# A change to a kernel

A Trainium2 kernel in raw Bass. Each change is traced through the code before it is run; then its result is given, and at the end why.

## The inputs

The reference program's inputs, by name, type and shape:

~~~text
x: float32 [2, 256, 256]
ctx_2048: float32 [2, 512, 256]
L0_attn_W_q: float32 [256, 256]
L0_attn_W_kv: float32 [256, 256]
L0_attn_W_o: float32 [256, 256]
L0_xattn_wq: float32 [256, 2048]
L0_xattn_wk: float32 [256, 512]
L0_xattn_wv: float32 [256, 512]
L0_xattn_wo: float32 [2048, 256]
L0_xattn_wk_ctx: float32 [256, 512]
L0_xattn_wv_ctx: float32 [256, 512]
L0_xattn_q_norm_w: float32 [128]
L0_xattn_k_norm_w: float32 [128]
L0_ffn_w_gate: float32 [1024, 256]
L0_ffn_w_up: float32 [1024, 256]
L0_ffn_w_down: float32 [256, 1024]
~~~

## The kernel

This version passes the check below. Parts that the changes do not touch are left out, as marked.

~~~python
from contextlib import ExitStack
import concourse.bass as bass
from concourse import mybir
F32 = mybir.dt.float32
F32R = mybir.dt.float32r
F16 = mybir.dt.float16
BF16 = mybir.dt.bfloat16
F8 = mybir.dt.float8e4
U32 = mybir.dt.uint32
I32 = mybir.dt.int32
ALU = mybir.AluOpType
ACT = mybir.ActivationFunctionType
AX = mybir.AxisListType
P = 128
B, L, D, T = 2, 256, 256, 512
SH, SD = 16, 16
NH, NKV, HD = 16, 4, 128
REP = NH // NKV
F = 1024
MXB = 32
TT = B * L // P
KD = D // P
# ... lines 23 to 30 stand in the diff
LIMIT = 60.0
CTX0, WKC, WVC, CTX1, WK, WV, WQ, WO, FFN = 0, 1, 2, 3, 4, 5, 6, 10, 14
CHUNKS = 20
RING = 3
ACT_SPLITS = 4
ITEMS = B * CT + TT
# ... lines 37 to 55 left out
def decoder_layer(nc, a, out):
    with ExitStack() as ctx:
        def sb(name, shape, dt):
            return ctx.enter_context(nc.sbuf_tensor(name, shape, dt))
        def sem(name):
            return ctx.enter_context(nc.semaphore(name))
# ... lines 62 to 68 stand in the diff
        small = sb("small", [P, 352], F32)
        shift = small[:, 0:1]
        bound = small[:, 1:4]
        minus_half = small[:, 4:36]
        norm_a = small[:, 36:164].rearrange("p (t c) -> p t c", t=TT)
        rms = small[:, 164:196].rearrange("p (i c) -> p i c", i=4)
# ... lines 75 to 88 stand in the diff
        w_down_t = sb("w_down_t", [P, F // P, D], BF16)
# ... lines 90 to 114 stand in the diff
        spec = scratch[:, 3072:5120].rearrange("p (t n) -> p t n", t=TT)
        w_ot = scratch[:, 5120:5632].rearrange("p (t n) -> p t n", t=KD)
        dft = scratch[:, 5632:5760]
        idft = scratch[:, 5760:6528].rearrange("p (t j n) -> p t j n", t=KD, j=3)
        m_out = scratch[:, 6528:7296].rearrange("p (j n) -> p j n", j=3)
        tri = scratch[:, 7296:7424]
        square = scratch[:, 7424:7936]
# ... lines 122 to 154 stand in the diff
        block = ctx.enter_context(nc.Block())
        def ring_arrived(eng, c):
            eng.wait_ge(ring_in[c % RING], 16 * (c // RING + 1))
        def chunk_source(c):
            if c in (CTX0, CTX1):
                b = 0 if c == CTX0 else 1
# ... lines 161 to 174 left out
        def _(sp):
            sp.dma_start(w_in[:, 0], a["w_q"].rearrange("(t p) i -> p t i", p=P)).then_inc(S["d_w_in"], 16)
            sp.dma_start(w_in[:, 1], a["w_kv"].rearrange("(t p) i -> p t i", p=P)).then_inc(S["d_w_in"], 16)
            for c in range(CHUNKS):
                if c >= RING:
                    prev = c - RING
                    if prev < FFN:
                        sp.wait_ge(S["split_low"], prev + 1)
                    else:
                        sp.wait_ge(S["w_quantised"], prev - FFN + 1)
                src = chunk_source(c)
                sp.dma_start(ring[:, c % RING].rearrange("p (k n) -> p k n", k=src.shape[1]), src)\
                    .then_inc(ring_in[c % RING], 16)
            for tt in range(TT):
                sp.wait_ge(S["y_done"], tt + 1)
                sp.dma_start(out.rearrange("(t p) n -> p t n", p=P)[:, tt, :], result[:, tt, :]).then_inc(S["d_out"], 16)
            sp.wait_ge(S["d_out"], 16 * TT)
        @block.gpsimd
# ... lines 193 to 198 stand in the diff
                i = ln[0]
                ln[0] += 1
                var = mean_var[:, i % 2, 1:2]
                pool.wait_ge(S["ln_stats"], i + 1)
                pool.tensor_scalar(var, var, LN_EPS, None, ALU.add).then_inc(S["ln_var"], 1)
                pool.wait_ge(S["ln_var"], i + 1)
                pool.tensor_tensor(var, var, minus_half[:, 0:1], ALU.pow).then_inc(S["ln_inv"], 1)
            def rms_inverse(i, slot, k):
                pool.wait_ge(S[k + "_sum"], i + 1)
                pool.tensor_scalar(rms[:, slot, 0:4], rms_in[:, slot, :], 1.0 / HD, RMS_EPS * WSCALE ** 2,
                                   ALU.mult, ALU.add).then_inc(S[k + "_var"], 1)
# ... lines 210 to 212 left out
            def scale_heads(i, slot, k, buf, roped):
                rms_inverse(i, slot, k)
                pool.wait_ge(S[k + "_roped"], i + 1)
                if roped:
                    pool.tensor_tensor(rot_a[:, buf], rot_a[:, buf], rot_b[:], ALU.add).then_inc(S[k + "_added"], 1)
# ... lines 218 to 222 left out
            for what, i in order:
                if what == "split" and i >= ACT_SPLITS:
                    ring_arrived(pool, i)
                    pool.tensor_scalar(pair[:, i, 0], ring[:, i % RING], WSCALE, 0.0, ALU.mult, ALU.add)\
                        .then_inc(S["split_high_p"], 1)
                elif what == "unit":
                    pool.wait_ge(S["norm_sum"], i + 1)
                    pool.tensor_tensor(norm_a[:, i], norm_a[:, i], minus_half, ALU.pow).then_inc(S["norm_inv"], 1)
                elif what == "norm":
                    ln_inverse()
                elif what == "kv_scale":
                    _, _, seq, _ = item_place(i)
                    scale_heads(i, i % 2, "k", i % 2, i - B * CT + 1 if seq else 0)
            def q_half(j):
                scale_heads(j, 2 + j % 2, "q", j % 2, j + 1)
            q_half(0)
            q_half(1)
# ... lines 240 to 267 stand in the diff
        def _(act):
            act.dma_start(table[:], a["table"]).then_inc(S["d_table"], 16)
            act.dma_start(rope_in, a["rope"]).then_inc(S["d_table"], 16)
            act.dma_start(dft, a["dft"]).then_inc(S["d_dft"], 16)
            act.dma_start(xt, a["x_t"].rearrange("(k p) n -> p k n", p=P)).then_inc(S["d_xt"], 16)
            act.dma_start(w_ot, a["w_ot"].rearrange("(t p) n -> p t n", p=P)).then_inc(S["d_w_ot"], 16)
# ... lines 274 to 276 left out
            def take_projection(i, k, bank, buf):
                act.wait_ge(S[k + "_projected"], i + 1)
                act.copy(rot_in[:, buf], bank)
                act.activation(rot_b[:], bank, ACT.Square).then_inc(S[k + "_out"], 1)
            for what, i in order:
                if what == "combine":
                    for s in range(4):
                        act.wait_ge(S["combined"], s + 1)
                        dst = (w_spec[:, 0], w_spec[:, 1], m_out[:, 0:2].rearrange("p j n -> p (j n)"), m_out[:, 2])[s]
                        act.copy(dst, ps[:, 6 + s % 2, 0:dst.shape[-1]]).then_inc(S["combine_out"], 1)
                elif what == "split" and i < ACT_SPLITS:
                    ring_arrived(act, i)
                    act.activation(pair[:, i, 0], ring[:, i % RING], ACT.Copy,
                                   scale=1.0 if i in (CTX0, CTX1) else WSCALE).then_inc(S["split_high"], 1)
                elif what == "project":
# ... lines 292 to 295 left out
                    act.activation(square, ps[:, 6 + i % 2], ACT.Square).then_inc(S["spec_out"], 1)
                elif what == "spectrum_turn":
# ... lines 298 to 300 left out
                    act.copy(prod_t[:, i % 2].rearrange("p j n -> p (j n)"), ps[:, 6 + i % 2, 0:384])\
                        .then_inc(S["spec_turn_out"], 1)
                elif what == "kv_project":
                    b, kt, _, _ = item_place(i)
                    if i >= 1:
                        act.wait_ge(S["k_scaled"], i)
# ... lines 307 to 316 stand in the diff
                    act.copy(kt_h[:, b, :, kt * P:(kt + 1) * P], ps[:, 4 + i % 2].rearrange("p (g n) -> p g n", g=NKV))\
                        .then_inc(S["k_high"], 1)
                elif what == "x1_turn":
                    act.wait_ge(S["x1_turned"], i + 1)
                    act.copy(x1_pair[:, 0, :, i * P:(i + 1) * P], ps[:, 6 + i % 2, 0:256].rearrange("p (k n) -> p k n", k=KD))\
                        .then_inc(S["x1_high"], 1)
            def q_take(j):
                if j >= 1:
                    act.wait_ge(S["q_scaled"], j)
                else:
# ... lines 327 to 369 stand in the diff
                else:
                    act.copy(w_down_t[:, :, (f - 4) * P:(f - 3) * P], src.rearrange("p (k n) -> p k n", k=F // P))\
# ... lines 372 to 391 stand in the diff
                act.copy(xq_t.rearrange("p k n -> p (k n)"), half16(ps[:, 6])[:, 0:256]).then_inc(S["xq_out"], 1)
                act.wait_ge(S["gate_up_done"], tt + 1)
                if tt >= 1:
                    act.wait_ge(S["gated"], tt)
                act.activation(silu, ps[:, 0:2].rearrange("p c n -> p (c n)"), ACT.Silu).then_inc(S["silu_done"], 1)
                act.wait_ge(S["iq_turned"], tt + 1)
                act.copy(iq_t.rearrange("p k n -> p (k n)"), half16(ps[:, 4])).then_inc(S["iq_out"], 1)
        @block.vector
        def _(dve):
            count = {}
            def step(ins, name):
                count[name] = count.get(name, 0) + 1
                ins.then_inc(S[name], 1)
                dve.wait_ge(S[name], count[name])
            dve.wait_ge(S["d_table"], 32)
            swapped = [w.rearrange("p (c d) -> p c d", c=2)[:, ::-1, :] for w in (wqn, wkn)]
            for m, w in enumerate((wqn, wkn)):
                straight = w.rearrange("p (c d) -> p c d", c=2)
                for half in range(2):
                    dst = [rope[:, 2 * m + s, half * P:(half + 1) * P].rearrange("p (c d) -> p c d", c=2) for s in (0, 1)]
                    dve.tensor_tensor(dst[0], cos_t[:, half], straight, ALU.mult)
# ... lines 413 to 427 stand in the diff
                else:
                    dve.wait_ge(S["split_high_p"], high)
                dve.scalar_tensor_tensor(out=dst, in0=ring[:, c % RING], scalar=scale, in1=h,
                                         op0=ALU.mult, op1=ALU.subtract).then_inc(S["split_low"], 1)
            ln = [0]
            def layer_norm(src, bank, dst, y, done):
# ... lines 434 to 441 left out
                dve.wait_ge(S["ln_inv"], i + 1)
# ... lines 443 to 446 left out
            def rotate(i, k, slot, buf, table_row, half):
# ... lines 448 to 450 left out
                src = heads(rot_in[:, buf])
# ... lines 452 to 464 left out
            for what, i in order:
# ... lines 466 to 513 left out
                elif what == "kv_turn":
                    b, kt, _, _ = item_place(i)
                    dve.wait_ge(S["k_high"], i + 1)
                    dve.tensor_tensor(kt_l[:, b, :, kt * P:(kt + 1) * P], ps[:, 4 + i % 2].rearrange("p (g n) -> p g n", g=NKV),
                                      kt_h[:, b, :, kt * P:(kt + 1) * P], ALU.subtract).then_inc(S["k_low"], 1)
            def q_rotate(j):
                if j >= 2:
                    dve.wait_ge(S["q_turned"], j - 1)
                else:
                    dve.wait_ge(S["k_turned"], ITEMS)
                rotate(j, "q", 2 + j % 2, j % 2, 0, j % 2)
            def q_low(j):
                n, half = j // 2, j % 2
                dve.wait_ge(S["q_high"], j + 1)
# ... lines 528 to 569 stand in the diff
                if n % NKV:
                    dve.wait_ge(S["attn_added"], n)
                res = x1[:, 2 * b:2 * b + 2].rearrange("p t n -> p (t n)")
                dve.scalar_tensor_tensor(out=res, in0=ps[:, 7], scalar=WSCALE ** -2, in1=res, op0=ALU.mult, op1=ALU.add)\
                    .then_inc(S["attn_added"], 1)
# ... lines 575 to 585 left out
            def quantise_weight(f, part):
                c = FFN + f
                y = ring[:, c % RING]
                name = "mx_step"
                if part == 0:
                    ring_arrived(dve, c)
                    block_exponents(y, 32, name, 2, 0.25)
                    step(dve.tensor_tensor(blocks(y), blocks(y), per_block(block_inv, 32), ALU.mult), name)
                elif part == 1:
                    if f >= 1:
                        dve.wait_ge(S["ffn_turned"], f)
                    step(dve.tensor_scalar(w_unit[:].bitcast(U32), y.bitcast(U32), EXPONENT, None, ALU.bitwise_and), name)
                    step(dve.tensor_scalar(w_unit[:], w_unit[:], 1.0, 1.5 * 2.0 ** 22, ALU.max, ALU.mult), name)
                elif part == 2:
                    step(dve.tensor_tensor(y, y, w_unit[:], ALU.add), name)
                    step(dve.tensor_tensor(y, y, w_unit[:], ALU.subtract), name)
                else:
                    step(dve.tensor_scalar(y, y, 6.0, -6.0, ALU.min, ALU.max), name)
                    dve.tensor_tensor(blocks(w_quant), blocks(y), per_block(block_scale, 32), ALU.mult)\
                        .then_inc(S["w_quantised"], 1)
            def quantise_activation(src, n, dst, done):
                nb, name = n // MXB, "x_quant_step"
                block_exponents(src, nb, name, -4, 16.0)
                step(dve.tensor_tensor(blocks(y8[:, 0:n]), blocks(src), per_block(block_inv, nb), ALU.mult, saturate=False), name)
                step(dve.tensor_scalar(clipped[:, 0:n], y8[:, 0:n], 7.5 / 64, -7.5 / 64, ALU.min, ALU.max), name)
                dve.tensor_tensor(blocks(dst), blocks(clipped[:, 0:n]), per_block(block_scale, nb), ALU.mult)\
                    .then_inc(S[done], 1)
# ... lines 613 to 653 stand in the diff
            for tt in range(TT):
                if tt % 2 == 0:
                    dve.wait_ge(S["attn_added"], (tt // 2 + 1) * NKV)
                layer_norm(x1[:, tt], None, x_tok[:, tt], None, "normed")
                dve.wait_ge(S["normed"], TT + tt + 1)
                if tt >= 1:
                    dve.wait_ge(S["iq_turned"], tt)
                quantise_activation(x_tok[:, tt], D, xq, "x_quantised")
                dve.wait_ge(S["silu_done"], tt + 1)
                if tt >= 1:
                    dve.wait_ge(S["i_quantised"], tt)
                step(dve.tensor_tensor(inter, silu, ps[:, 2:4].rearrange("p c n -> p (c n)"), ALU.mult), "gated")
                dve.wait_ge(S["xq_turned"], tt + 1)
                quantise_activation(inter, F, iq, "i_quantised")
                dve.wait_ge(S["down_done"], tt + 1)
                layer_norm(x_tok[:, tt], ps[:, 5, 0:256], result[:, tt], y_tail[:, tt % 2], "y_done")
        @block.tensor
        def _(pe):
            free = {6: None, 7: None}
            def take(bank):
                if free[bank] is not None:
                    pe.wait_ge(S[free[bank][0]], free[bank][1])
            def three(dst, lhs, rhs, start, stop):
                pe.matmul(dst, lhs[0], rhs[0], start=start, stop=False)
                pe.matmul(dst, lhs[0], rhs[1], start=False, stop=False)
                return pe.matmul(dst, lhs[1], rhs[0], start=False, stop=stop)
            def chunk(slot, k):
                return [pair[:, slot, s, k * W:(k + 1) * W] for s in (0, 1)]
            for what, i in order:
# ... lines 683 to 701 left out
                elif what == "project":
                    bank = 6 + i % 2
# ... lines 704 to 710 left out
                elif what == "cumsum":
                    bank = 6 + i
# ... lines 713 to 720 left out
                elif what == "spectrum_turn":
                    bank, half = 6 + i % 2, i % 2
# ... lines 723 to 728 left out
                elif what == "attn_out":
                    bank = 6 + i % 2
# ... lines 731 to 737 left out
                elif what == "x1_turn":
                    bank = 6 + i % 2
# ... lines 740 to 745 left out
                elif what == "kv_project":
# ... lines 747 to 749 left out
                    slots = (WK, WV) if seq else (WKC, WVC)
# ... lines 751 to 753 left out
                    for m, name in enumerate(("k_projected", "v_projected")):
                        if m == 1 and i >= 2:
                            pe.wait_ge(S["v_out"], i - 1)
                        for k in range(KD):
                            if seq:
                                t0 = (2 * b + half) * P
# ... lines 760 to 764 left out
                elif what == "kv_turn":
                    if i >= 2:
                        pe.wait_ge(S["k_low"], i - 1)
                    pe.wait_ge(S["k_scaled"], i + 1)
                    for g in range(NKV):
                        last = pe.transpose(ps[:, 4 + i % 2, g * P:(g + 1) * P], rot_a[:, i % 2, g * P:(g + 1) * P], ident)
                    last.then_inc(S["k_turned"], 1)
# ... lines 772 to 784 stand in the diff
                for h in range(REP):
                    last = pe.transpose(ps[:, 6, h * P:(h + 1) * P], rot_a[:, j % 2, h * P:(h + 1) * P], ident)
# ... lines 787 to 842 stand in the diff
                pe.wait_ge(S["o_low"], n + 1)
                pe.wait_ge(S["split_low"], WO + g + 1)
                for qb in range(2):
# ... lines 846 to 890 stand in the diff
                take(6)
                for k in range(KD):
                    last = pe.transpose(half16(ps[:, 6])[:, k * P:(k + 1) * P], iq[:, k * P:(k + 1) * P], ident_b[:])
                last.then_inc(S["xq_turned"], 1)
                free[6] = ("xq_out", tt + 1)
# ... lines 896 to 902 stand in the diff
                    for k in range(KD):
                        last = pe.matmul(ps[:, c], xq_t[:, k], w_gate_up_t[:, k, c * W:(c + 1) * W], start=(k == 0), stop=(k == KD - 1))
# ... lines 905 to 911 stand in the diff
                pe.wait_ge(S["iq_out"], tt + 1)
                if tt >= 1:
                    pe.wait_ge(S["y_done"], tt)
                for k in range(F // P):
                    last = pe.matmul(ps[:, 5, 0:256], iq_t[:, k], w_down_t[:, k], start=(k == 0), stop=(k == F // P - 1))
                last.then_inc(S["down_done"], 1)
def _tables(np):
    i = np.arange(P)
    ident = np.eye(P, dtype=np.float32)
    causal = np.where(i[:, None] > i[None, :], np.float32(-1e30), np.float32(0)).astype(np.float32)
# ... lines 922 to 940 left out
def kernel(**inputs):
# ... lines 942 to 945 left out
    ident, rope, dft, idft, tri = _tables(np)
# ... lines 947 to 962 left out
~~~

## The check

Each version is built for the chip and then run in the instruction-level simulator with its race detector on. The run must end, and the outputs must be finite and agree with the reference within bounds. A version can fail by a data race, a semaphore race, a deadlock, NaN or inf, wrong values, a read of memory that it has not written, or a refusal by the build. The simulator fills memory that was never written with NaN and refuses most reads of bytes that still belong to an earlier tile.

## Change 1, to the kernel above

~~~diff
--- before.py
+++ after.py
@@ -23,8 +23,11 @@
 CT = T // P
 KT = CT + L // P
 NG = B * NKV
-UNITS = NG * KT
 W = 512
+UNITS = [(kt, qb) for kt in range(KT) for qb in range(2) if kt < KT - 1 or qb == 1]
+NU = len(UNITS)
+PBUF, SBANKS, LAG = 4, 3, 2
+VW = HD + 1
 WSCALE = 256.0
 RMS_EPS, LN_EPS = 1e-6, 1e-5
 EXPONENT = 0x7F800000
@@ -62,7 +65,6 @@
         table = sb("table", [P, 3 * P], F32)
         ident, wqn, wkn = (table[:, m * P:(m + 1) * P] for m in range(3))
         ones = sb("ones", [P, P], F32)
-        ones_r = sb("ones_r", [P, P], F32R)
         ident_b = sb("ident_b", [P, P], BF16)
         causal_b = sb("causal_b", [P, P], BF16)
         rope = sb("rope", [P, 4, 256], F32)
@@ -75,14 +77,12 @@
         stats = small[:, 196:208].rearrange("p (i c) -> p i c", i=2)
         mean_var = small[:, 208:212].rearrange("p (i c) -> p i c", i=2)
         rowsum = small[:, 212:220]
-        rowsum_l = small[:, 220:228]
         block_max = small[:, 228:260]
         block_inv = small[:, 260:292]
         block_scale = small[:, 292:324]
         rms_in = small[:, 324:340].rearrange("p (i c) -> p i c", i=4)
-        rowsum_r = sb("rowsum_r", [P, 2, 8], F32R)
         ring = sb("ring", [P, RING, 1024], F32)
-        pair = sb("pair", [P, 10, 2, 1024], F16)
+        pair = sb("pair", [P, FFN, 2, 1024], F16)
         x_tok = sb("x_tok", [P, TT, D], F32)
         x1 = sb("x1", [P, TT, D], F32)
         x1_pair = sb("x1_pair", [P, 2, KD, B * L], F16)
@@ -90,25 +90,20 @@
         w_gate_up_t = pair[:, 4:6].rearrange("p s c n -> p (s c n)").bitcast(BF16).rearrange("p (k n) -> p k n", k=KD)
         kt_h = sb("kt_h", [P, B, NKV, KT * P], F16)
         kt_l = sb("kt_l", [P, B, NKV, KT * P], F16)
-        v_raw = sb("v_raw", [P, B * KT, NKV * HD], F32)
-        rope_in = v_raw[:, B * KT - 2:].rearrange("p t n -> p (t n)")[:, 0:640]
+        values_in = sb("values_in", [P, B * KT, NKV, VW], F32)
+        rot_in = sb("rot_in", [P, 2, W], F32)
+        rot_a = sb("rot_a", [P, 2, W], F32)
+        rot_b = sb("rot_b", [P, W], F32)
+        o_pair = sb("o_pair", [P, 2, 1024], F16)
+        scratch = sb("scratch", [P, 10752], F32)
+        tail = scratch[:, 5120:10752]
+        p_f = scratch[:, 0:PBUF * W].rearrange("p (i n) -> p i n", i=PBUF)
+        o_tok = scratch[:, 2048:3072].rearrange("p (q h d) -> p q h d", q=2, h=REP)
+        qt = scratch[:, 3072:5120].bitcast(F16).rearrange("p (i c n) -> p i c n", i=2, c=2)
+        rope_in = scratch[:, 8192:8832]
         causal = rope_in[:, 0:P]
         cos_t = rope_in[:, 128:384].rearrange("p (h c d) -> p h c d", h=2, c=2)
         sin_t = rope_in[:, 384:640].rearrange("p (h c d) -> p h c d", h=2, c=2)
-        v_h = sb("v_h", [P, 2, KT, HD], F32R)
-        v_l = sb("v_l", [P, 2, KT, HD], F32R)
-        rot_in = sb("rot_in", [P, 2, W], F32)
-        rot_a = sb("rot_a", [P, 2, W], F32)
-        rot_b = sb("rot_b", [P, W], F32)
-        p_h = sb("p_h", [P, 2, 1024], F32R)
-        p_l = sb("p_l", [P, 2, 1024], F32R)
-        o_pair = sb("o_pair", [P, 2, 1024], F16)
-        diag = sb("diag", [P, 2, 4, P], F32R)
-        scratch = sb("scratch", [P, 8192], F32)
-        p_f = scratch[:, 0:3072].rearrange("p (i n) -> p i n", i=3)
-        acc = scratch[:, 3072:5120].rearrange("p (i n) -> p i n", i=2)
-        o_raw = scratch[:, 5120:6144]
-        qt = scratch[:, 6144:8192].bitcast(F16).rearrange("p (i c n) -> p i c n", i=2, c=2)
         w_in = scratch[:, 0:1024].rearrange("p (m t i) -> p m t i", m=2, t=KD)
         xt = scratch[:, 1024:2048].rearrange("p (k n) -> p k n", k=KD)
         w_spec = scratch[:, 2048:3072].rearrange("p (k n) -> p k n", k=KD)
@@ -122,33 +117,37 @@
         prod = scratch[:, 0:1024].rearrange("p (h n) -> p h n", h=2)
         prod_t = scratch[:, 1024:1792].rearrange("p (i j n) -> p i j n", i=2, j=3)
         y_ln = scratch[:, 7424:7936].rearrange("p (i n) -> p i n", i=2)
-        silu = scratch[:, 0:1024]
-        inter = scratch[:, 1024:2048]
-        y8 = scratch[:, 2048:2304].bitcast(F8)
-        clipped = scratch[:, 2304:2816].bitcast(BF16)
-        iq = scratch[:, 2816:3328].bitcast(BF16)
-        xq_t = scratch[:, 3328:3456].bitcast(BF16).rearrange("p (k n) -> p k n", k=KD)
-        iq_t = scratch[:, 3456:3968].bitcast(BF16).rearrange("p (k n) -> p k n", k=F // P)
-        result = scratch[:, 3968:4992].rearrange("p (t n) -> p t n", t=TT)
-        y_tail = scratch[:, 4992:5504].rearrange("p (i n) -> p i n", i=2)
+        silu = tail[:, 0:1024]
+        inter = tail[:, 1024:2048]
+        y8 = tail[:, 2048:2304].bitcast(F8)
+        clipped = tail[:, 2304:2816].bitcast(BF16)
+        iq = tail[:, 2816:3328].bitcast(BF16)
+        xq_t = tail[:, 3328:3456].bitcast(BF16).rearrange("p (k n) -> p k n", k=KD)
+        iq_t = tail[:, 3456:3968].bitcast(BF16).rearrange("p (k n) -> p k n", k=F // P)
+        result = tail[:, 3968:4992].rearrange("p (t n) -> p t n", t=TT)
+        y_tail = tail[:, 4992:5504].rearrange("p (i n) -> p i n", i=2)
         w_unit = sb("w_unit", [P, 1024], F32)
         w_quant = w_unit[:, 0:512].bitcast(BF16)
         ps = ctx.enter_context(nc.psum_tensor("ps", [P, 8, W], F32))
         def scores_bank(u):
-            return ps[:, 2 * (u % 2):2 * (u % 2) + 2, :]
-        o_banks = ps[:, 4:6, :]
+            return ps[:, u % SBANKS]
+        def o_place(qb, h):
+            return (3 + qb, h) if h < 3 else (5, qb)
+        def o_slots(bank):
+            slots = 3 if bank < 5 else 2
+            return ps[:, bank, 0:slots * VW].rearrange("p (c e) -> p c e", c=slots)
         def half16(bank):
             return bank.bitcast(BF16)
         S = {n: sem(n) for n in (
             "d_table d_w_in d_xt d_dft d_w_ot d_idft_tri d_x d_out "
-            "combine_out spec_out spec_turn_out k_out v_out k_high x1_high split_high exp_done p_high "
-            "q_out q_high o_out o_high ffn_turn_out silu_done xq_out iq_out "
+            "combine_out spec_out spec_turn_out k_out v_out k_high x1_high split_high exp_done "
+            "q_out q_high o_high ffn_turn_out silu_done xq_out iq_out "
             "consts const_step split_low norm_sum unit_done product_step product_done residual ln_stats ln_step normed "
-            "k_sum k_roped k_low x1_low p_low q_sum q_roped q_low v_split recip recip_h recip_l diag_done "
-            "normalised o_low attn_added mx_step w_quantised x_quant_step x_quantised gated i_quantised y_done "
-            "pool_consts split_high_p norm_inv ln_var ln_inv k_var k_inv k_added k_scaled q_var q_inv q_added q_scaled summed "
+            "k_sum k_roped k_low x1_low q_sum q_roped q_low recip drained "
+            "o_low attn_added mx_step w_quantised x_quant_step x_quantised gated i_quantised y_done "
+            "pool_consts split_high_p norm_inv ln_var ln_inv k_var k_inv k_added k_scaled q_var q_inv q_added q_scaled "
             "combined projected cumsummed spec_turned attn_out_done k_projected v_projected k_turned x1_turned "
-            "scored pv_done q_projected q_turned row_summed spread wo_done ffn_turned xq_turned gate_up_done iq_turned down_done"
+            "scored pv_done q_projected q_turned o_turned wo_done ffn_turned xq_turned gate_up_done iq_turned down_done"
         ).split()}
         ring_in = [sem(f"ring_in{i}") for i in range(RING)]
         order = prologue_order()
@@ -193,6 +192,7 @@
         def _(pool):
             pool.memset(ones[:], 1.0).then_inc(S["pool_consts"], 1)
             pool.memset(minus_half, -0.5).then_inc(S["pool_consts"], 1)
+            pool.memset(values_in[:, :, :, HD:VW], 1.0).then_inc(S["pool_consts"], 1)
             pool.wait_ge(S["pool_consts"], 2)
             ln = [0]
             def ln_inverse():
@@ -240,28 +240,15 @@
             def wo_high(g):
                 c = WO + g
                 ring_arrived(pool, c)
-                pool.tensor_scalar(pair[:, c - WO, 0], ring[:, c % RING], WSCALE, 0.0, ALU.mult, ALU.add)\
+                pool.tensor_scalar(pair[:, c, 0], ring[:, c % RING], WSCALE, 0.0, ALU.mult, ALU.add)\
                     .then_inc(S["split_high_p"], 1)
-            def add_probs(n, kt):
-                u = n * KT + kt
-                a_n = acc[:, n % 2]
-                pool.wait_ge(S["exp_done"], u + 1)
-                if kt == 1:
-                    if n >= 2:
-                        pool.wait_ge(S["row_summed"], n - 1)
-                    pool.tensor_tensor(a_n, p_f[:, (u - 1) % 3], p_f[:, u % 3], ALU.add).then_inc(S["summed"], 1)
-                else:
-                    pool.wait_ge(S["summed"], n * (KT - 1) + kt - 1)
-                    lo = W if kt == KT - 1 else 0
-                    pool.tensor_tensor(a_n[:, lo:], a_n[:, lo:], p_f[:, u % 3, lo:], ALU.add).then_inc(S["summed"], 1)
             for n in range(NG):
-                for kt in range(KT):
-                    if kt >= 1:
-                        add_probs(n, kt)
-                    if n + 1 < NG and kt in (1, 2):
-                        q_half(2 * (n + 1) + kt - 1)
-                    if n == 0 and kt in (2, 3, 4, 5):
-                        wo_high(kt - 2)
+                if n + 1 < NG:
+                    q_half(2 * (n + 1))
+                    q_half(2 * (n + 1) + 1)
+                if n == 0:
+                    for g in range(NKV):
+                        wo_high(g)
             for tt in range(2 * TT):
                 ln_inverse()
         @block.scalar
@@ -307,10 +294,9 @@
                     if i >= 2:
                         act.wait_ge(S["k_roped"], i - 1)
                     take_projection(i, "k", ps[:, i % 2], i % 2)
-                    if i == 0:
-                        act.wait_ge(S["consts"], 1)
                     act.wait_ge(S["v_projected"], i + 1)
-                    act.copy(v_raw[:, b * KT + kt], ps[:, 2 + i % 2]).then_inc(S["v_out"], 1)
+                    act.copy(values_in[:, b * KT + kt, :, 0:HD], ps[:, 2 + i % 2].rearrange("p (g d) -> p g d", g=NKV))\
+                        .then_inc(S["v_out"], 1)
                 elif what == "kv_turn":
                     b, kt, _, _ = item_place(i)
                     act.wait_ge(S["k_turned"], i + 1)
@@ -327,43 +313,30 @@
                     act.wait_ge(S["k_scaled"], ITEMS)
                 if j >= 2:
                     act.wait_ge(S["q_roped"], j - 1)
-                take_projection(j, "q", ps[:, 6], j % 2)
+                take_projection(j, "q", ps[:, 6 + j % 2], j % 2)
             def q_high(j):
                 n, half = j // 2, j % 2
                 act.wait_ge(S["q_turned"], j + 1)
                 if n >= 2:
-                    act.wait_ge(S["scored"], (n - 1) * KT)
+                    act.wait_ge(S["scored"], (n - 1) * NU)
                 act.copy(qt[:, n % 2, 0, half * W:(half + 1) * W], ps[:, 6]).then_inc(S["q_high"], 1)
             for j in range(2):
                 q_take(j)
                 q_high(j)
             def probs(u):
-                kt = u % KT
-                lo = W if kt == KT - 1 else 0
                 act.wait_ge(S["scored"], u + 1)
-                if u >= 3:
-                    m = u - 3
-                    act.wait_ge(S["summed"], (m // KT) * (KT - 1) + max(m % KT, 1))
-                    act.wait_ge(S["p_low"], m + 1)
-                act.activation(p_f[:, u % 3, lo:], scores_bank(u).rearrange("p c n -> p (c n)")[:, lo:], ACT.Exp,
-                               bias=shift, scale=HD ** -0.5).then_inc(S["exp_done"], 1)
-                act.wait_ge(S["exp_done"], u + 1)
-                if u >= 2:
-                    act.wait_ge(S["pv_done"], u - 1)
-                act.copy(p_h[:, u % 2, lo:], p_f[:, u % 3, lo:]).then_inc(S["p_high"], 1)
-            def o_take(n):
-                act.wait_ge(S["pv_done"], (n + 1) * KT)
-                if n >= 1:
-                    act.wait_ge(S["o_low"], n)
-                act.copy(o_raw, o_banks.rearrange("p c n -> p (c n)")).then_inc(S["o_out"], 1)
+                if u >= PBUF:
+                    act.wait_ge(S["pv_done"], u - PBUF + 1)
+                act.activation(p_f[:, u % PBUF], scores_bank(u), ACT.Exp, bias=shift, scale=HD ** -0.5)\
+                    .then_inc(S["exp_done"], 1)
             def o_high(n):
-                act.wait_ge(S["normalised"], 2 * (n + 1))
+                act.wait_ge(S["o_turned"], n + 1)
                 if n >= 1:
                     act.wait_ge(S["wo_done"], n)
-                act.copy(o_pair[:, 0], o_raw).then_inc(S["o_high"], 1)
+                act.copy(o_pair[:, 0], ps[:, 6:8].rearrange("p c n -> p (c n)")).then_inc(S["o_high"], 1)
             def ffn_take(f):
                 act.wait_ge(S["ffn_turned"], f + 1)
-                src = half16(ps[:, 6])
+                src = half16(ps[:, 7])
                 if f < 4:
                     act.copy(w_gate_up_t[:, :, f * W:(f + 1) * W], src.rearrange("p (k n) -> p k n", k=KD))\
                         .then_inc(S["ffn_turn_out"], 1)
@@ -372,20 +345,16 @@
                         .then_inc(S["ffn_turn_out"], 1)
             act.wait_ge(S["consts"], 1)
             for n in range(NG):
-                for kt in range(KT):
-                    u = n * KT + kt
-                    probs(u)
-                    if n + 1 < NG and kt in (0, 1):
-                        q_take(2 * (n + 1) + kt)
-                    if n >= 1 and kt == 1:
-                        o_take(n - 1)
-                    if kt == 2 and 1 <= n <= 6:
+                for t in range(NU):
+                    probs(n * NU + t)
+                    if n + 1 < NG and t in (2, 3):
+                        q_take(2 * (n + 1) + t - 2)
+                    if n >= 1 and t == 5:
+                        o_high(n - 1)
+                    if n + 1 < NG and t in (7, 9):
+                        q_high(2 * (n + 1) + (t - 7) // 2)
+                    if 1 <= n <= 6 and t == 0:
                         ffn_take(n - 1)
-                    if n + 1 < NG and kt in (3, 4):
-                        q_high(2 * (n + 1) + kt - 3)
-                    if n >= 1 and kt == 5:
-                        o_high(n - 1)
-            o_take(NG - 1)
             o_high(NG - 1)
             for tt in range(TT):
                 act.wait_ge(S["xq_turned"], tt + 1)
@@ -413,15 +382,12 @@
                     dve.tensor_tensor(dst[1], sin_t[:, half], swapped[m], ALU.mult)
                 dve.tensor_reduce(bound[:, m:m + 1], w, AX.X, ALU.max, apply_absolute_value=True)
             dve.tensor_copy(ident_b[:], ident)
-            dve.tensor_copy(causal_b[:], causal)
-            dve.wait_ge(S["pool_consts"], 1)
-            step(dve.tensor_copy(ones_r[:], ones[:]), "const_step")
+            step(dve.tensor_copy(causal_b[:], causal), "const_step")
             step(dve.tensor_tensor(bound[:, 2:3], bound[:, 0:1], bound[:, 1:2], ALU.mult), "const_step")
             step(dve.tensor_scalar(bound[:, 2:3], bound[:, 2:3], -(HD ** 0.5), LIMIT, ALU.mult, ALU.add), "const_step")
             dve.tensor_scalar(shift, bound[:, 2:3], 0.0, None, ALU.min).then_inc(S["consts"], 1)
             def split_low(c, high, scale):
-                dst = pair[:, c if c < WO else c - WO, 1]
-                h = pair[:, c if c < WO else c - WO, 0]
+                dst, h = pair[:, c, 1], pair[:, c, 0]
                 ring_arrived(dve, c)
                 if c < ACT_SPLITS:
                     dve.wait_ge(S["split_high"], high)
@@ -528,42 +494,22 @@
                 cols = slice(half * W, (half + 1) * W)
                 dve.tensor_tensor(qt[:, n % 2, 1, cols], ps[:, 6], qt[:, n % 2, 0, cols], ALU.subtract)\
                     .then_inc(S["q_low"], 1)
-            def v_split(n):
-                b, g = divmod(n, NKV)
-                if n >= 2:
-                    dve.wait_ge(S["pv_done"], (n - 1) * KT)
-                else:
-                    dve.wait_ge(S["v_out"], ITEMS)
-                src = v_raw[:, b * KT:(b + 1) * KT, g * HD:(g + 1) * HD]
-                step(dve.tensor_copy(v_h[:, n % 2], src), "v_split")
-                dve.tensor_tensor(v_l[:, n % 2], src, v_h[:, n % 2].bitcast(F32), ALU.subtract).then_inc(S["v_split"], 1)
-                count["v_split"] += 1
-            def p_low(u):
-                lo = W if u % KT == KT - 1 else 0
-                dve.wait_ge(S["p_high"], u + 1)
-                dve.tensor_tensor(p_l[:, u % 2, lo:], p_f[:, u % 3, lo:], p_h[:, u % 2, lo:].bitcast(F32), ALU.subtract)\
-                    .then_inc(S["p_low"], 1)
-            def reciprocals(n):
-                dve.wait_ge(S["row_summed"], n + 1)
-                step(dve.reciprocal(rowsum, ps[:, 7, 0:8]), "recip")
-                step(dve.tensor_copy(rowsum_r[:, 0], rowsum), "recip_h")
-                step(dve.tensor_tensor(rowsum_r[:, 1], rowsum, rowsum_r[:, 0].bitcast(F32), ALU.subtract), "recip_l")
-            def make_diag(n, qb):
-                i = 2 * n + qb
-                if i >= 1:
-                    dve.wait_ge(S["spread"], i)
-                for part in range(2):
-                    r = rowsum_r[:, part, 4 * qb:4 * qb + 4].bitcast(F32).unsqueeze(2).broadcast_to([P, 4, P])
-                    last = dve.tensor_tensor(diag[:, part], ident.unsqueeze(1).broadcast_to([P, 4, P]), r, ALU.mult)
-                last.then_inc(S["diag_done"], 1)
-            def normalise(n, qb):
-                dve.wait_ge(S["spread"], 2 * n + qb + 1)
-                dve.wait_ge(S["o_out"], n + 1)
-                cols = slice(qb * W, (qb + 1) * W)
-                dve.tensor_tensor(o_raw[:, cols], ps[:, 7], o_raw[:, cols], ALU.mult).then_inc(S["normalised"], 1)
+            def drain(n):
+                dve.wait_ge(S["pv_done"], (n + 1) * NU)
+                if n >= 1:
+                    dve.wait_ge(S["o_turned"], n)
+                for bank in (3, 4, 5):
+                    o = o_slots(bank)
+                    slots = o.shape[1]
+                    inverse = rowsum[:, (bank - 3) * 3:(bank - 3) * 3 + slots]
+                    dst = o_tok[:, bank - 3, 0:3] if bank < 5 else o_tok[:, :, 3]
+                    step(dve.reciprocal(inverse, o[:, :, HD]), "recip")
+                    dve.tensor_tensor(dst, o[:, :, 0:HD], inverse.unsqueeze(2).broadcast_to([P, slots, HD]), ALU.mult)\
+                        .then_inc(S["drained"], 1)
             def o_low(n):
                 dve.wait_ge(S["o_high"], n + 1)
-                dve.tensor_tensor(o_pair[:, 1], o_raw, o_pair[:, 0], ALU.subtract).then_inc(S["o_low"], 1)
+                dve.tensor_tensor(o_pair[:, 1], ps[:, 6:8].rearrange("p c n -> p (c n)"), o_pair[:, 0], ALU.subtract)\
+                    .then_inc(S["o_low"], 1)
             def add_heads(n):
                 b = n // NKV
                 dve.wait_ge(S["wo_done"], n + 1)
@@ -613,41 +559,27 @@
             for j in range(2):
                 q_rotate(j)
                 q_low(j)
-            v_split(0)
             for n in range(NG):
-                for kt in range(KT):
-                    u = n * KT + kt
-                    p_low(u)
-                    if n + 1 < NG and kt in (0, 1):
-                        q_rotate(2 * (n + 1) + kt)
-                    if n >= 2 and kt == 1:
-                        add_heads(n - 2)
-                    if n >= 1 and kt == 3:
-                        reciprocals(n - 1)
-                        make_diag(n - 1, 0)
-                    if n >= 1 and kt == 4:
-                        normalise(n - 1, 0)
-                        make_diag(n - 1, 1)
-                    if n >= 1 and kt == 5:
-                        normalise(n - 1, 1)
+                for t in range(NU):
+                    if n >= 1 and t == 2:
+                        drain(n - 1)
+                    if n + 1 < NG and t in (3, 4):
+                        q_rotate(2 * (n + 1) + t - 3)
+                    if n >= 1 and t == 5:
                         o_low(n - 1)
-                    if n == 0 and kt >= 2:
-                        split_low(WO + kt - 2, ITEMS and WO + kt - 2 - ACT_SPLITS + 1, WSCALE)
-                    if n < 6 and kt in (1, 2, 3, 4):
-                        quantise_weight(n, kt - 1) if n else None
-                    if n + 1 < NG and kt in (3, 4):
-                        q_low(2 * (n + 1) + kt - 3)
-                    if n + 1 < NG and kt == 2:
-                        v_split(n + 1)
+                    if n < 6 and t in (0, 6, 8, 10):
+                        quantise_weight(n, (0, 6, 8, 10).index(t)) if n else None
+                    if n == 0 and t in (5, 6, 7, 8):
+                        split_low(WO + t - 5, WO + t - 5 - ACT_SPLITS + 1, WSCALE)
+                    if n >= 1 and t == 8:
+                        add_heads(n - 1)
+                    if n + 1 < NG and t in (7, 9):
+                        q_low(2 * (n + 1) + (t - 7) // 2)
                 if n == 0:
                     for part in range(4):
                         quantise_weight(0, part)
             n = NG - 1
-            add_heads(n - 1)
-            reciprocals(n)
-            for qb in range(2):
-                make_diag(n, qb)
-                normalise(n, qb)
+            drain(n)
             o_low(n)
             add_heads(n)
             xq = iq[:, 0:256]
@@ -772,13 +704,13 @@
             def q_project(j):
                 n, half = j // 2, j % 2
                 b, g = divmod(n, NKV)
-                take(6)
+                take(6 + j % 2)
                 pe.wait_ge(S["split_low"], WQ + g + 1)
                 t0 = (2 * b + half) * P
                 for k in range(KD):
-                    last = three(ps[:, 6], [x1_pair[:, s, k, t0:t0 + P] for s in (0, 1)], chunk(WQ + g, k), k == 0, k == KD - 1)
+                    last = three(ps[:, 6 + j % 2], [x1_pair[:, s, k, t0:t0 + P] for s in (0, 1)], chunk(WQ + g, k), k == 0, k == KD - 1)
                 last.then_inc(S["q_projected"], 1)
-                free[6] = ("q_out", j + 1)
+                free[6 + j % 2] = ("q_out", j + 1)
             def q_turn(j):
                 take(6)
                 pe.wait_ge(S["q_scaled"], j + 1)
@@ -787,56 +719,46 @@
                 last.then_inc(S["q_turned"], 1)
                 free[6] = ("q_low", j + 1)
             def scores(u):
-                n, kt = divmod(u, KT)
+                n, (kt, qb) = u // NU, UNITS[u % NU]
                 b, g = divmod(n, NKV)
-                if u >= 2:
-                    pe.wait_ge(S["exp_done"], u - 1)
-                else:
+                if u >= SBANKS:
+                    pe.wait_ge(S["exp_done"], u - SBANKS + 1)
+                elif u == 0:
                     pe.wait_ge(S["k_out"], ITEMS)
                     pe.wait_ge(S["v_out"], ITEMS)
-                if kt == 0:
+                if u % NU == 0:
                     pe.wait_ge(S["q_low"], 2 * n + 2)
                     pe.wait_ge(S["k_low"], ITEMS)
                 keys = [k[:, b, g, kt * P:(kt + 1) * P] for k in (kt_h, kt_l)]
-                for qb in range(2):
-                    if kt == KT - 1 and qb == 0:
-                        continue
-                    bank = scores_bank(u)[:, qb]
-                    masked = kt >= CT and kt - CT == qb
-                    last = three(bank, keys, [qt[:, n % 2, s, qb * W:(qb + 1) * W] for s in (0, 1)], True, not masked)
-                    if masked:
-                        last = pe.matmul(bank.rearrange("p (h n) -> p h n", h=REP), ident_b[:],
-                                         causal_b[:].unsqueeze(1).broadcast_to([P, REP, P]), start=False, stop=True)
+                masked = kt - CT == qb
+                last = three(scores_bank(u), keys, [qt[:, n % 2, s, qb * W:(qb + 1) * W] for s in (0, 1)], True, not masked)
+                if masked:
+                    last = pe.matmul(scores_bank(u).rearrange("p (h n) -> p h n", h=REP), ident_b[:],
+                                     causal_b[:].unsqueeze(1).broadcast_to([P, REP, P]), start=False, stop=True)
                 last.then_inc(S["scored"], 1)
             def values(u):
-                n, kt = divmod(u, KT)
-                pe.wait_ge(S["p_low"], u + 1)
-                if kt == 0:
-                    pe.wait_ge(S["v_split"], 2 * n + 2)
-                    if n >= 1:
-                        pe.wait_ge(S["o_out"], n)
-                vs = [v[:, n % 2, kt] for v in (v_h, v_l)]
+                n, (kt, qb) = u // NU, UNITS[u % NU]
+                b, g = divmod(n, NKV)
+                pe.wait_ge(S["exp_done"], u + 1)
+                if u == 0:
+                    pe.wait_ge(S["pool_consts"], 3)
+                if n >= 1 and kt == 0:
+                    pe.wait_ge(S["drained"], 3 * n)
+                for h in range(REP):
+                    bank, slot = o_place(qb, h)
+                    last = pe.matmul(ps[:, bank, slot * VW:(slot + 1) * VW], p_f[:, u % PBUF, h * P:(h + 1) * P],
+                                     values_in[:, b * KT + kt, g, :], start=(kt == 0 and slot == 0),
+                                     stop=((bank, kt, slot) in ((3, KT - 2, 2), (4, KT - 1, 2), (5, KT - 1, 1))))
+                last.then_inc(S["pv_done"], 1)
+            def o_turn(n):
+                take(6)
+                take(7)
+                pe.wait_ge(S["drained"], 3 * (n + 1))
                 for qb in range(2):
-                    if kt == KT - 1 and qb == 0:
-                        continue
-                    last = three(o_banks[:, qb], vs, [p[:, u % 2, qb * W:(qb + 1) * W] for p in (p_h, p_l)],
-                                 kt == 0, kt == (KT - 1 if qb else KT - 2))
-                last.then_inc(S["pv_done"], 1)
-            def row_sums(n):
-                take(7)
-                pe.wait_ge(S["summed"], (n + 1) * (KT - 1))
-                for c in range(8):
-                    last = pe.matmul(ps[:, 7, c:c + 1], acc[:, n % 2, c * P:(c + 1) * P], ones[:, 0:1], start=True, stop=True)
-                last.then_inc(S["row_summed"], 1)
-                free[7] = ("recip", n + 1)
-            def spread(n, qb):
-                take(7)
-                pe.wait_ge(S["diag_done"], 2 * n + qb + 1)
-                for part in range(2):
-                    last = pe.matmul(ps[:, 7], ones_r[:], diag[:, part].rearrange("p h n -> p (h n)"),
-                                     start=(part == 0), stop=(part == 1))
-                last.then_inc(S["spread"], 1)
-                free[7] = ("normalised", 2 * n + qb + 1)
+                    for h in range(REP):
+                        last = pe.transpose(ps[:, 6 + qb, h * P:(h + 1) * P], o_tok[:, qb, h, :], ident)
+                last.then_inc(S["o_turned"], 1)
+                free[6] = free[7] = ("o_low", n + 1)
             def project_heads(n):
                 g = n % NKV
                 take(7)
@@ -846,45 +768,42 @@
                     for h in range(REP):
                         cols = slice(qb * W + h * P, qb * W + (h + 1) * P)
                         last = three(ps[:, 7, qb * 256:(qb + 1) * 256], [o_pair[:, s, cols] for s in (0, 1)],
-                                     [pair[:, g, s, h * 256:(h + 1) * 256] for s in (0, 1)], h == 0, h == REP - 1)
+                                     [pair[:, WO + g, s, h * 256:(h + 1) * 256] for s in (0, 1)], h == 0, h == REP - 1)
                 last.then_inc(S["wo_done"], 1)
                 free[7] = ("attn_added", n + 1)
             def ffn_turn(f):
-                take(6)
+                take(7)
                 pe.wait_ge(S["w_quantised"], f + 1)
-                bank = half16(ps[:, 6])
+                bank = half16(ps[:, 7])
                 for t in range(8):
                     src = ((t % 4) * 256 + (t // 4) * P) if f < 4 else t * P
                     last = pe.transpose(bank[:, t * P:(t + 1) * P], w_quant[:, src:src + P], ident_b[:])
                 last.then_inc(S["ffn_turned"], 1)
-                free[6] = ("ffn_turn_out", f + 1)
+                free[7] = ("ffn_turn_out", f + 1)
             for j in range(2):
                 q_project(j)
                 q_turn(j)
             for n in range(NG):
-                for kt in range(KT):
-                    u = n * KT + kt
+                for t in range(NU):
+                    u = n * NU + t
                     scores(u)
-                    if u >= 2:
-                        values(u - 2)
-                    if n >= 2 and kt == 0:
-                        project_heads(n - 2)
-                    if n + 1 < NG and kt in (0, 1):
-                        q_project(2 * (n + 1) + kt)
-                    if n >= 1 and kt == 2:
-                        row_sums(n - 1)
-                        if n <= 6:
-                            ffn_turn(n - 1)
-                    if n + 1 < NG and kt in (3, 4):
-                        q_turn(2 * (n + 1) + kt - 3)
-                    if n >= 1 and kt in (3, 4):
-                        spread(n - 1, kt - 3)
-            values(UNITS - 2)
-            values(UNITS - 1)
-            project_heads(NG - 2)
-            row_sums(NG - 1)
-            spread(NG - 1, 0)
-            spread(NG - 1, 1)
+                    if n + 1 < NG and t == 2:
+                        q_project(2 * (n + 1) + 1)
+                    if u >= LAG:
+                        values(u - LAG)
+                    if n + 1 < NG and t == 1:
+                        q_project(2 * (n + 1))
+                    if n >= 1 and t == 4:
+                        o_turn(n - 1)
+                    if n >= 1 and t == 6:
+                        project_heads(n - 1)
+                    if n + 1 < NG and t in (6, 8):
+                        q_turn(2 * (n + 1) + (t - 6) // 2)
+                    if 1 <= n <= 6 and t == 0:
+                        ffn_turn(n - 1)
+            for u in range(NG * NU - LAG, NG * NU):
+                values(u)
+            o_turn(NG - 1)
             project_heads(NG - 1)
             for tt in range(TT):
                 pe.wait_ge(S["x_quantised"], tt + 1)
@@ -896,7 +815,7 @@
                 pe.wait_ge(S["xq_out"], tt + 1)
                 if tt == 0:
                     pe.wait_ge(S["ffn_turn_out"], 6)
-                    pe.wait_ge(S["exp_done"], UNITS)
+                    pe.wait_ge(S["exp_done"], NG * NU)
                 else:
                     pe.wait_ge(S["gated"], tt)
                 for c in range(4):
@@ -905,7 +824,7 @@
                 last.then_inc(S["gate_up_done"], 1)
                 pe.wait_ge(S["i_quantised"], tt + 1)
                 if tt == 0:
-                    pe.wait_ge(S["o_out"], NG)
+                    pe.wait_ge(S["drained"], 3 * NG)
                 for k in range(F // P):
                     last = pe.transpose(half16(ps[:, 4])[:, k * P:(k + 1) * P], iq[:, k * P:(k + 1) * P], ident_b[:])
                 last.then_inc(S["iq_turned"], 1)
~~~

### Trace

1. Hunks in order.
 - Constants: `UNITS` becomes a list of (kt, qb); `NU`, `PBUF=4`, `SBANKS=3`, `LAG=2`, `VW=129`.
 - SBUF: `ones_r`, `rowsum_r`, `v_h/v_l`, `p_h/p_l`, `diag` go; `pair` has 14 slots; `values_in` replaces `v_raw`; `scratch` is 10752 wide, with `p_f` 0:2048, `o_tok` 2048:3072, `qt` 3072:5120, `rope_in` 8192:8832 and `tail` from 5120.
 - PSUM: scores in banks 0-2, outputs in 3-5, banks 6 and 7 shared.
 - Semaphores: `drained` and `o_turned` are new; `summed`, `row_summed`, `spread` and `v_split` are among those that go.
 - Pool: third memset; no probability sums. ACT: one exp per unit, `o_high` from PSUM. DVE: `drain`, rescheduled work. PE: transposed values product, `o_turn`; `ffn_turn` moves to bank 7.

2. Sizes. CT=4, KT=6, so kt 0..4 give two units and kt=5 gives one: NU=11, 88 units in all. SBUF bytes per partition: table 1536, ones 512, ident_b and causal_b 512, rope 4096, small 1408, ring 12288, pair 57344, x_tok, x1, x1_pair and w_down_t 16384, kt_h and kt_l 24576, values_in 24768, rot_* 10240, o_pair 4096, scratch 43008, w_unit 4096. The total is 204864, against about 208 KiB (212992). It fits, with about 8,000 to spare. Tail need: 5120+5504=10624, below 10752.

3. Scratch aliases. `qt` now lies over `spec`. Can `q_high(0)` overwrite a live spectrum? Its ACT queue first waited `k_scaled` for ITEMS=12, and the sequence items are projected from `x1_pair`, downstream of the spectral output. The spectrum is finished by then. `o_tok` over `w_spec` and `p_f` over `w_in`/`xt`/`prod` come later still. `rope_in` at 8192 lies above every printed prologue buffer (they end at 7936); its later overlap is with `iq`, `xq_t` and `iq_t`, after `consts`. This makes the removed `consts` wait in `kv_project` unnecessary, and `act.wait_ge(S["consts"], 1)` still precedes the exps that read `shift`.

4. `values_in`. ACT writes columns 0:128 and Pool writes column 128: different bytes. PE waits `v_out` 12 at u=0 of `scores` and `pool_consts` 3 at u=0 of `values`, so both parts have a writer and a wait. Pool's own wait for 2 now has three increments behind it. Can the third arrive before the second? Each Q7 core serves its queue in order, and an instruction completes only when all eight are done, so the second memset completes no later than the third. DVE lost its wait on `pool_consts`, along with the printed read of `ones` it served; any use of `ones` in the omitted lines cannot be checked.

5. PSUM accumulation. For group 0, u=0 is (0,0): h=0 starts bank 3, h=1,2 go to slots 1,2 without start, and h=3 starts bank 5 slot 0. u=1 starts bank 4 and writes bank 5 slot 1 without start. Does the lack of start on those slots add stale data? The Trainium skill's PSUM page says the first start clears the bits of the whole bank on the written quadrants, and later matmuls on disjoint columns overwrite where bits are clear. Every start comes first in its bank, so the sums are right. Widths are 387, 387 and 258 columns. Stops fall on (4, slot 2), (5, slot 2), (5, slot 1): the last write to each bank.

6. Values and layout. `p_f[:, h*P:]` is [keys, queries], stationary; the product is [queries, 129], and column 128 is the row sum. `rowsum` pieces are 0:3, 3:6, 6:8. `o_tok[:, :, 3]` takes bank 5 by qb. Transposing puts [d, q] at bank 6+qb, column h*128, which `project_heads` reads at `qb * W + h * P`. The mask test `kt - CT == qb` selects (4,0) and (5,1). The DVE multiply has one PSUM input.

7. Score and probability rings. `scores(3)` waits `exp_done` 1, freeing bank 0. `probs(4)` waits `pv_done` 1, freeing `p_f` slot 0. At u=87 the waits are `exp_done` 85 and `pv_done` 84. Banks 4 and 5 are released from the key turns by `k_low` 12, banks 0-3 by `k_out` and `v_out`.

8. Group 0 order. PE t=1 projects q 2 into bank 6 after `q_low` 2, and t=2 projects q 3 into bank 7 after `q_out` 2. ACT takes them at t=2 and t=3; the latter waits `q_scaled` 3, from DVE t=3 and Pool. Pool now runs both halves before `wo_high`. Can DVE `split_low(10)` at t=5 block what Pool needs? DVE rotated q 3 at t=4, so Pool reaches `wo_high(0)`. Its count is 10-4+1=7: six prologue splits plus this one. Chunk 13 needs `split_low` 11, given at t=5. PE t=8 needs `q_low` 3, which DVE gives at t=7 after ACT's t=7 `q_high`. No cycle.

9. Group 1. PE t=0 turns weight 0 in bank 7 after `q_out` 4; ACT drains it at t=0, so the t=2 projection passes. `values(11)` waits `drained` 3; DVE `drain(0)` at t=2 needs `pv_done` 11, signalled at PE t=1. `o_turn(0)` at t=4 waits `q_out` 5 and 6 (ACT t=2, 3). ACT `o_high(0)` at t=5 needs `scored` 17 first, which PE issues at t=5 without needing ACT's t=5. DVE `o_low(0)` then opens `project_heads(0)` at t=6; `add_heads(0)` is DVE t=8. In group 2, `ffn_turn(1)` takes bank 7 after `attn_added` 1 and `w_quantised` 2 (DVE t=10). All met.

10. Reuse. `drain(n)` waits `o_turned` n before rewriting `o_tok`; `o_high(n)` waits `wo_done` n before `o_pair`, and `o_low` follows it. `q_high` for n≥2 waits `scored` (n-1)*11, the end of the previous user of that `qt` half. WO now occupies pair slots 10-13, written under the same indices that `project_heads` reads.

11. End. Group 7 does `o_turn(6)` after `q_low` 16 and `attn_added` 6. After the loop come `values(86)` and `values(87)`, then `o_turn(7)` on `o_low` 7, `attn_added` 7 and `drained` 24. Gate/up writes bank 3 after only `exp_done` 88 and `ffn_turn_out` 6 directly. Is bank 3 drained? `x_quantised` 1 follows `attn_added`, hence `wo_done` 8, `o_turned` 8 and `drained` 24. Ordered. The weight turns number six on each side (f 0..5).

12. Weighing. No fault follows from the printed lines. The riskiest new access is the reuse of banks 3-5 by the next group while DVE drains them; `pe.wait_ge(S["drained"], 3 * n)` closes it for both kt=0 units. Remaining doubt lies in omitted uses of `ones` and in how the simulator treats one accumulation group spanning slots. The forecast is that the run completes with correct values.

Verdict before the run: it passes the check (chance of passing: 84 in 100).

### Result

The version passed the check.

## Why change 1 passed

A near version deadlocked:

~~~text
DeadlockException: Deadlock detected!
simulate(): machine quiescent with 10 timeline(s) still parked — deadlock:
  Core 0: DVE waits for PE, PE waits for DVE.
  Core 0: DVE is stuck at I-1353 (TensorScalarPtr, kernel.py:543): ffn_turned (Sem181) is 0 and must be >= 1. PE I-2532 (Matmult, kernel.py:780) would add 1, but comes 20 instructions after I-2509, where PE is stuck; 5 more instructions would add to it.
  Core 0: PE is stuck at I-2509 (EventSemaphore, just before kernel.py:718): q_low (Sem141) is 4 and must be >= 5. DVE I-1358 (TensorTensor, kernel.py:495) would add 1, but comes 3 instructions after I-1353, where DVE is stuck; 11 more instructions would add to it.
[cut]
~~~

From that version to this one:

~~~diff
--- before.py
+++ after.py
@@ -354,5 +354,5 @@
                     if n + 1 < NG and t in (7, 9):
                         q_high(2 * (n + 1) + (t - 7) // 2)
-                    if 1 <= n <= 6 and t == 10:
+                    if 1 <= n <= 6 and t == 0:
                         ffn_take(n - 1)
             o_high(NG - 1)
@@ -800,5 +800,5 @@
                     if n + 1 < NG and t in (6, 8):
                         q_turn(2 * (n + 1) + (t - 6) // 2)
-                    if 1 <= n <= 6 and t == 9:
+                    if 1 <= n <= 6 and t == 0:
                         ffn_turn(n - 1)
             for u in range(NG * NU - LAG, NG * NU):
~~~

The easiest break is a crossing of in-order queues at the weight transposes. In group 1 the DVE runs `quantise_weight(1, 1)` at t=6. It first meets `dve.wait_ge(S["ffn_turned"], f)` with f=1, because part 1 rewrites `w_unit`, whose bytes `w_quant` shares and `ffn_turn(0)` reads.

The near version put that turn at PE t == 9. Before it, at t=8, `q_turn(5)` calls `take(6)`, which waits for the `q_low` 5 recorded by `q_turn(4)`. That increment is `q_low(4)`, DVE t=7, queued behind the t=6 wait. The message shows this pair: DVE needs `ffn_turned` 1 and PE needs `q_low` 5, with each increment queued behind the other's wait.

This version issues the turn under `if 1 <= n <= 6 and t == 0:`, before either query turn. Its inputs come from group 0: `w_quantised` 1 and, for bank 7, `q_out` 4.

The ACT hunk has to move too. PE t=2 takes bank 7 and waits for `ffn_turn_out` 1. With `ffn_take` left at t=10, ACT would park at t=3 in `probs(14)`, on `scored` 15, which PE issues only after that step (not run).

The rule comes from the code's waits and the message: a wait must not sit ahead of work that its own increment needs.

On a chip. No chip run of this version is shown, and a pass in the simulator leaves that open.

The trace in hindsight. Step 9 decided it: it places the turn at t=0 and shows bank 7 free and drained in time. But it never tests `dve.wait_ge(S["ffn_turned"], f)`, the wait that deadlocked the near version, so "All met" covers it unproved. Step 12 names banks 3-5 as the riskiest access instead.

Step 11 is false in "after only `exp_done` 88 and `ffn_turn_out` 6 directly": PE also waits directly for `x_quantised` 1 and `xq_out` 1 first. Its ordering conclusion holds.

The other recounted figures agree, including 204864 bytes and `q_out` 5 and 6. Step 3's claim that sequence items come from `x1_pair` rests partly on left-out lines. The pass settles, for the simulator, the doubts about `ones` and the accumulation groups that span slots.

To carry over. When a PE step that frees a shared buffer moves within a hand-ordered loop, check that no earlier wait on PE needs work that another engine has queued behind its wait for that step, and move the step's evacuation with it when later steps take its bank.
